# A change to a kernel

A Trainium2 kernel in Tile for eight cores. Each change is traced through the code before it is run; then its result is given, and at the end why.

## The inputs

From the reference program:

~~~python
kernel_name = 'mk_conv_seq_d1_conv_nhwc768_a02469'
_drawn_inputs = setup_float32
def setup_float32(seed: int = 0):
    np.random.seed(seed)
    _w = jnp.asarray
    def _rec_inputs():
        import jax
        import jax.numpy as jnp
        _gk = jax.random.key(0)
        x = -4.65e-05 + 0.9999 * jax.random.normal(jax.random.fold_in(_gk, 1), (4, 128, 128, 768), jnp.float32)
        return x
    x = _rec_inputs()
    def _L0_conv_setup():
        import jax, jax.numpy as jnp
        import numpy as np
        NUM_HEADS = 8
        HIDDEN_SIZE = 768
        BLOCK = HIDDEN_SIZE // NUM_HEADS
        FACTOR = 1
        LAMBDA = 0.01
        FRACTION = 1.0
        SCALE = 0.02
        def softshrink(x, lambd):
            return jnp.where(x > lambd, x - lambd, jnp.where(x < -lambd, x + lambd, jnp.zeros_like(x)))
        key = jax.random.key(0)
        k = jax.random.split(key, 5)
        B, H, W = (4, 128, 128)
        x = jax.random.normal(k[0], (B, H, W, HIDDEN_SIZE), dtype=jnp.float32)
        w1 = SCALE * jax.random.normal(k[1], (2, NUM_HEADS, BLOCK, BLOCK * FACTOR), dtype=jnp.float32)
        b1 = SCALE * jax.random.normal(k[2], (2, NUM_HEADS, BLOCK * FACTOR), dtype=jnp.float32)
        w2 = SCALE * jax.random.normal(k[3], (2, NUM_HEADS, BLOCK * FACTOR, BLOCK), dtype=jnp.float32)
        b2 = SCALE * jax.random.normal(k[4], (2, NUM_HEADS, BLOCK), dtype=jnp.float32)
        return {'x': x, 'w1': w1, 'b1': b1, 'w2': w2, 'b2': b2}
    _L0_conv_all = _L0_conv_setup()
    _L0_conv_in = {k: v for k, v in _L0_conv_all.items() if k in ('w1', 'b1', 'w2', 'b2', )}
    del _L0_conv_all
    return {
        "x": x,
        "L0_conv_w1": _L0_conv_in["w1"],
        "L0_conv_b1": _L0_conv_in["b1"],
        "L0_conv_w2": _L0_conv_in["w2"],
        "L0_conv_b2": _L0_conv_in["b2"],
    }
def setup_float32(seed=0):
    import zlib
    import numpy as np
    out = dict(_drawn_inputs(seed))
    spreads = {}
    factors = {'L0_conv_b1': 200.0, 'L0_conv_b2': 200.0}
    for name, (base, spread) in spreads.items():
        noise = np.random.default_rng([zlib.crc32(name.encode()), seed]).standard_normal(out[name].shape)
        drawn = base * np.exp(spread * noise) if base else spread * noise
        out[name] = jnp.asarray(drawn.astype(out[name].dtype))
    for name, factor in factors.items():
        out[name] = (out[name] * factor).astype(out[name].dtype)
    return out
def setup_inputs():
    return {k: jnp.asarray(v).astype(jnp.bfloat16) for k, v in setup_float32(0).items()}
~~~

## The kernel

This version passes the check below.

~~~python
from contextlib import nullcontext
from functools import partial
import numpy as np
import ml_dtypes
from concourse import mybir, bass
from concourse.libnrt import PhysicalAddress, get_dma_mask_from_physical, logical_to_physical_core_id
FP = mybir.dt.float32
BF = mybir.dt.bfloat16
ACT = mybir.ActivationFunctionType
OP = mybir.AluOpType
EN = mybir.EngineType
LAM = 0.01
CW, NB = 4, 5
YS = 194
DBF = (0, 1, 2, 4, 5, 7, 8, 10)
ELAG = 2
NA, KB, BLEAD, CLEAD = 10, 8, 5, 12
NCH = 4 * (128 // CW)
def input_shard_spec():
    ax = ("core_a", "core_b", "hbm")
    return {
        "x": (None, None, None, ax),
        "L0_conv_w1": (None, ax, None, None),
        "L0_conv_b1": (None, ax, None),
        "L0_conv_w2": (None, ax, None, None),
        "L0_conv_b2": (None, ax, None),
    }
def _tables():
    n = np.arange(128)
    k = np.arange(65)
    th = 2 * np.pi * np.outer(n, k) / 128
    c, s = np.cos(th), np.sin(th)
    fa = np.concatenate([c, s[:, 1:64]], 1)
    fb = np.concatenate([c, -s], 1)
    fc = np.concatenate([-s, -c], 1)
    slots = [0, 64]
    for j in range(1, 64):
        slots += [j, 128 - j]
    slots = np.array(slots)
    td = 2 * np.pi * np.outer(slots, n) / 128
    dc, ds = np.cos(td), np.sin(td)
    kws = list(range(1, 64)) + [0, 64]
    a = np.array([2.0] * 63 + [1.0, 1.0])[:, None]
    te = 2 * np.pi * np.outer(np.array(kws), n) / 128
    e = np.concatenate([a * np.cos(te), -2 * np.sin(te[:63])], 0) / (128 * 128)
    return np.concatenate([fa, fb, fc, dc, ds, e, np.eye(128), -fc], 1).astype(np.float32)
def kernel(tc, ins, outs):
    nc = tc.nc
    out = outs[0]
    x = ins["x"]
    tab = _tables()
    ncol = tab.shape[1]
    tabd = nc.inline_tensor(tab.astype(ml_dtypes.bfloat16), name="dft_tables")
    lam = np.zeros((31, 192), np.float32)
    lhi = np.float32(ml_dtypes.bfloat16(LAM))
    lam[0] = lhi
    lam[1] = np.float32(LAM) - lhi
    lamd = nc.inline_tensor(lam.astype(ml_dtypes.bfloat16), name="lam_rows")
    bb = np.zeros((32, 2), np.float32)
    bb[0:3, 0] = 1.0
    bbd = nc.inline_tensor(bb, name="bias_rows")
    spid = nc.sync.partition_id()
    with (
        tc.sbuf_pool(name="const", bufs=1) as cp,
        tc.sbuf_pool(name="xp", bufs=4) as xp,
        tc.sbuf_pool(name="big", bufs=1) as bp,
        tc.sbuf_pool(name="asmp", bufs=1) as ap,
        tc.tile_pool(name="ps", bufs=4, space=bass.MemoryType.PSUM) as pp,
    ):
        xts = [None] * 4
        def load_x(b):
            xts[b] = xp.tile([128, 128, 96], BF, name="xt")
            nc.sync.dma_start(out=xts[b][:], in_=x[b])
        load_x(0)
        ft = cp.tile([128, ncol], BF, name="ft")
        nc.scalar.dma_start(out=ft[:], in_=tabd[:, :])
        FA = ft[:, 0:128]
        FB = ft[:, 128:258]
        FC = ft[:, 258:388]
        DC = ft[:, 388:516]
        DS = ft[:, 516:644]
        FE = ft[:, 644:772]
        ident = ft[:, 772:900]
        FN = ft[:, 900:1030]
        w1 = cp.tile([128, 3, 128], BF, name="w1")
        w2 = cp.tile([128, 2, 192], BF, name="w2")
        bst = cp.tile([128, 2], BF, name="bst")
        bias = cp.tile([128, 2], FP, name="bias")
        m2l = cp.tile([128, 1], FP, name="m2l")
        wz = cp.tile([128, 512], BF, name="wz", tag="s", bufs=4)
        nc.vector.memset(wz[:], 0.0)
        psw = pp.tile([128, 2, 512], FP, name="ps")
        for i in range(34):
            nc.tensor.matmul(psw[:, 0, :], lhsT=wz[:, 0:128], rhs=wz[:], start=True, stop=True)
        nc.vector.memset(w1[:], 0.0)
        nc.vector.memset(w2[:], 0.0)
        nc.vector.memset(bias[:], 0.0)
        nc.vector.memset(m2l[:], -2 * LAM)
        W1, W2, B1, B2 = (ins["L0_conv_" + n] for n in ("w1", "w2", "b1", "b2"))
        nc.scalar.dma_start(out=w1[:96, 0:2, :96], in_=W1[:, 0].rearrange("r i o -> i r o"))
        nc.scalar.dma_start(out=w2[:96, 0, :].rearrange("p (r o) -> p r o", r=2), in_=W2[:, 0].rearrange("r i o -> i r o"))
        nc.scalar.dma_start(out=w2[96:97, 0, :].rearrange("p (r o) -> p r o", r=2), in_=B2[:, 0:1].rearrange("r h o -> h r o"))
        nc.scalar.dma_start(out=w2[97:128, 0, :], in_=lamd[:, :])
        with nc.allow_non_contiguous_dma("bias"):
            nc.scalar.dma_start(out=bst[:96, :], in_=B1[:, 0].rearrange("r o -> o r"))
        nc.scalar.dma_start(out=bias[96:128, :], in_=bbd[:, :])
        load_x(1)
        load_x(2)
        load_x(3)
        nc.vector.tensor_copy(bias[:96, :], bst[:96, :])
        nc.scalar.mul(w1[:96, 2, :96], w1[:96, 1, :96], -1.0)
        nc.scalar.mul(w2[:96, 1, 0:96], w2[:96, 0, 96:192], -1.0)
        nc.scalar.copy(w2[:96, 1, 96:192], w2[:96, 0, 0:96])
        load = {"a": 0.0, "v": 0.0}
        def pick(n):
            ta, tv = 0.833 * n + 60, 1.04 * n + 75
            if load["a"] + ta <= load["v"] + tv:
                load["a"] += ta
                return True
            load["v"] += tv
            return False
        def evac(o, i, n):
            if pick(n):
                nc.scalar.copy(o, i)
            else:
                nc.vector.tensor_copy(o, i)
        def level():
            m = max(load.values())
            load["a"] = load["v"] = m
        def make_g(b):
            xt = xts[b]
            Gf = bp.tile([128, 128 * 96 + 32], BF, name="G", tag="P")
            nc.vector.memset(Gf[:, 12288:12320], 0.0)
            G = Gf[:, 0:12288].rearrange("p (k c) -> p k c", c=96)
            def stage_a(c0):
                ps = pp.tile([128, 8, 128], FP, name="ps")
                for c in range(8):
                    nc.tensor.matmul(ps[:, c, :], lhsT=xt[:, :, c0 + c], rhs=FA, start=True, stop=True)
                evac(G[:, :, c0:c0 + 8].rearrange("p k c -> p c k"), ps[:], 1024)
            return Gf, [partial(stage_a, c0) for c0 in range(0, 96, 8)]
        def unit(b, Gf, cc):
            xt = xts[b]
            Z = bp.tile([128, 128, 2, 65], BF, name="Z", tag="Q")
            Zp = Z[:].rearrange("p (t s) r k -> p s t (r k)", s=2)
            def gl(k):
                return Gf[:, k * 96:k * 96 + 128]
            def stage_b(g):
                ps = pp.tile([128, 2, 512], FP, name="ps")
                if g == 0:
                    nc.tensor.matmul(ps[:, 0, 0:130], lhsT=gl(0), rhs=FB, start=True, stop=True)
                    nc.tensor.matmul(ps[:, 0, 130:260], lhsT=gl(64), rhs=FB, start=True, stop=True)
                    evac(Z[:96, 0:2].rearrange("p s r k -> p s (r k)"), ps[:96, 0, 0:260].rearrange("p (s k) -> p s k", s=2), 260)
                    return
                j0 = 3 * g - 2
                if g >= 17:
                    for t in range(3):
                        j = j0 + t
                        lo, hi = ps[:, 0, 130 * t:130 * t + 130], ps[:, 1, 130 * t:130 * t + 130]
                        nc.tensor.matmul(lo, lhsT=gl(j), rhs=FB, start=True, stop=False)
                        nc.tensor.matmul(hi, lhsT=gl(j), rhs=FB, start=True, stop=False)
                        nc.tensor.matmul(lo, lhsT=gl(64 + j), rhs=FC, start=False, stop=True)
                        nc.tensor.matmul(hi, lhsT=gl(64 + j), rhs=FN, start=False, stop=True)
                    for h in range(2):
                        evac(Zp[:96, h, j0:j0 + 3], ps[:96, h, 0:390].rearrange("p (t k) -> p t k", t=3), 390)
                    return
                for t in range(3):
                    j = j0 + t
                    nc.tensor.matmul(ps[:, 0, 130 * t:130 * t + 130], lhsT=gl(j), rhs=FB, start=True, stop=True)
                    nc.tensor.matmul(ps[:, 1, 130 * t:130 * t + 130], lhsT=gl(64 + j), rhs=FC, start=True, stop=True)
                rb = cp.tile([128, 2, 3, 130], BF, name="rb", tag="s", bufs=4)
                evac(rb[:96].rearrange("p s t k -> p s (t k)"), ps[:96, :, 0:390], 780)
                nc.vector.tensor_tensor(Zp[:96, 0, j0:j0 + 3], rb[:96, 0], rb[:96, 1], op=OP.add)
                nc.vector.tensor_tensor(Zp[:96, 1, j0:j0 + 3], rb[:96, 0], rb[:96, 1], op=OP.subtract)
                load["v"] += 2 * (0.52 * 390 + 70)
            def relu_evac(o, i, r, m):
                if pick(m):
                    nc.scalar.activation(o, i, ACT.Relu, bias=bias[:, r:r + 1], scale=1.0)
                else:
                    nc.vector.tensor_scalar(o, i, bias[:, r:r + 1], 0.0, op0=OP.add, op1=OP.max)
            def stage_c1a(s0):
                ps = pp.tile([128, 2, 512], FP, name="ps")
                c1_mm(ps, Z[:96, s0:s0 + 7, 0, :], Z[:96, s0:s0 + 7, 1, :], 455)
                for r in range(2):
                    relu_evac(Z[:, s0:s0 + 7, r, :], ps[:, r, 0:455].rearrange("p (s w) -> p s w", w=65), r, 455)
            def c1_mm(ps, zr, zi, m):
                nc.tensor.matmul(ps[:, 0, 0:m], lhsT=w1[:96, 0, :], rhs=zr, start=True, stop=False)
                nc.tensor.matmul(ps[:, 0, 0:m], lhsT=w1[:96, 2, :], rhs=zi, start=False, stop=True)
                nc.tensor.matmul(ps[:, 1, 0:m], lhsT=w1[:96, 0, :], rhs=zi, start=True, stop=False)
                nc.tensor.matmul(ps[:, 1, 0:m], lhsT=w1[:96, 1, :], rhs=zr, start=False, stop=True)
            nc1 = 0
            for nb in range(22):
                stage_b(nb)
                while nc1 < NA - 2 and nb >= BLEAD + 2 * nc1:
                    stage_c1a(7 * nc1)
                    nc1 += 1
            while nc1 < NA:
                stage_c1a(7 * nc1)
                nc1 += 1
            level()
            def stage_c1b(kws):
                ps = pp.tile([128, 2, 512], FP, name="ps")
                n = len(kws)
                m = (128 - 7 * NA) * n
                ks = slice(kws[0], kws[-1] + 1, kws[1] - kws[0])
                c1_mm(ps, Z[:96, 7 * NA:128, 0, ks], Z[:96, 7 * NA:128, 1, ks], m)
                for r in range(2):
                    relu_evac(Z[:, 7 * NA:128, r, ks], ps[:, r, 0:m].rearrange("p (s w) -> p s w", w=n), r, m)
            groups = [list(range(1 + 4 * g, min(5 + 4 * g, 64))) for g in range(16)] + [[0, 64]]
            cgroups = [list(range(k, min(k + KB, 64))) for k in range(1, 64, KB)] + [[0, 64]]
            Y = bp.tile([128, 96, YS], BF, name="Y", tag="P")
            ytmp = cp.tile([128, 96, 2], BF, name="ytmp", bufs=2)
            def stage_c2(g):
                kws = groups[g]
                ps = pp.tile([128, 4, 256], FP, name="ps")
                n = len(kws)
                for t, kw in enumerate(kws):
                    nc.tensor.matmul(ps[:, t, 0:192], lhsT=Z[:, :, 0, kw], rhs=w2[:, 0, :], start=True, stop=False)
                    nc.tensor.matmul(ps[:, t, 0:192], lhsT=Z[:, :, 1, kw], rhs=w2[:, 1, :], start=False, stop=True)
                k0 = kws[0]
                u = cp.tile([128, 4, 192], BF, name="u", tag="s", bufs=4)
                pv = ps[:, 0:n, 0:192]
                uv = u[:, 0:n, :]
                nc.scalar.activation(uv, pv, ACT.Relu, bias=-2 * LAM, scale=1.0)
                load["a"] += 0.833 * 192 * n + 60
                hyb = load["a"] + 690 < load["v"]
                if hyb:
                    v = cp.tile([128, 4, 192], BF, name="v", tag="s", bufs=4)
                    nc.scalar.activation(v[:, 0:n, :], pv, ACT.Relu, scale=-1.0)
                    load["a"] += 0.833 * 192 * n + 60
                for r in range(2):
                    rs = slice(96 * r, 96 * r + 96)
                    if g < 16:
                        d = Y[:, :, 64 + 65 * r + k0:64 + 65 * r + k0 + n]
                    else:
                        d = Y[:, :, 128:130] if r == 0 else ytmp[:]
                    uc = uv[:, :, rs].rearrange("p k c -> p c k")
                    if hyb:
                        nc.vector.tensor_tensor(d, uc, v[:, 0:n, rs].rearrange("p k c -> p c k"), op=OP.subtract)
                    else:
                        nc.vector.scalar_tensor_tensor(d, in0=pv[:, :, rs].rearrange("p k c -> p c k"), scalar=0.0, in1=uc, op0=OP.min, op1=OP.add)
                    load["v"] += 1.04 * 96 * n + 70
                if g < 16:
                    nc.vector.tensor_scalar(Y[:, :, k0 - 1:k0 - 1 + n], Y[:, :, 129 + k0:129 + k0 + n], -1.0, None, op0=OP.mult)
                else:
                    nc.vector.tensor_scalar(Y[:, :, 63:65], ytmp[:], -1.0, None, op0=OP.mult)
                load["v"] += 0.26 * 96 * n + 70
            nc1 = 0
            for g in range(17):
                while nc1 < len(cgroups) and KB * nc1 < 4 * g + 4 + CLEAD:
                    stage_c1b(cgroups[nc1])
                    nc1 += 1
                stage_c2(g)
            T = bp.tile([128, 96, 128], BF, name="T", tag="Q")
            def stage_d(g):
                c0 = 6 * g
                Tg = T[:, c0:c0 + 6, :]
                if g in DBF:
                    ps = pp.tile([128, 2, 512], FP, name="ps")
                    pv = ps[:, :, 0:390].rearrange("p h (t k) -> p h t k", k=130)
                    for t in range(6):
                        nc.tensor.matmul(pv[:, 0 if t < 3 else 1, t % 3, 0:65], lhsT=Y[:, c0 + t, 65:193], rhs=DC[:, 0:65], start=True, stop=True)
                    for t in range(6):
                        nc.tensor.matmul(pv[:, 0 if t < 3 else 1, t % 3, 65:130], lhsT=Y[:, c0 + t, 0:128], rhs=DS[:, 0:65], start=True, stop=True)
                    rb = cp.tile([128, 6, 2, 65], BF, name="rb", tag="s", bufs=4)
                    evac(rb[:].rearrange("p (h t) r k -> p h (t r k)", h=2), ps[:, :, 0:390], 780)
                    nc.vector.tensor_tensor(Tg[:, :, 0:65], rb[:, :, 0, :], rb[:, :, 1, :], op=OP.add)
                    nc.vector.tensor_tensor(Tg[:, :, 127:64:-1], rb[:, :, 0, 1:64], rb[:, :, 1, 1:64], op=OP.subtract)
                    load["v"] += 2 * (0.52 * 390 + 70)
                else:
                    ps = pp.tile([128, 8, 128], FP, name="ps")
                    for c in range(6):
                        nc.tensor.matmul(ps[:, c, :], lhsT=Y[:, c0 + c, 65:193], rhs=DC, start=True, stop=False)
                        nc.tensor.matmul(ps[:, c, :], lhsT=Y[:, c0 + c, 0:128], rhs=DS, start=False, stop=True)
                    evac(Tg, ps[:, 0:6, :], 768)
            def stage_e(g, w0, wn):
                nch = 1024 // wn
                c0 = nch * g
                ps = pp.tile([128, nch, wn], FP, name="ps")
                ws = slice(w0, w0 + wn)
                xv = xt[:, ws, c0:c0 + nch].rearrange("p w c -> p c w")
                hc = nch // 2
                onpe = w0 == 0 and c0 + nch == 96
                for h in range(2):
                    ident_h = onpe and h == 1
                    if ident_h:
                        nc.tensor.matmul(ps[:, hc:nch, :], lhsT=ident, rhs=xv[:, hc:nch, :], start=True, stop=False)
                    for c in range(hc * h, hc * h + hc):
                        nc.tensor.matmul(ps[:, c, :], lhsT=T[:, c0 + c, :], rhs=FE[:, ws], start=not ident_h, stop=not ident_h or c == nch - 1)
                if onpe:
                    nc.vector.tensor_tensor(xv[:, 0:hc, :], ps[:, 0:hc, :], xv[:, 0:hc, :], op=OP.add)
                    nc.scalar.copy(xv[:, hc:nch, :], ps[:, hc:nch, :])
                    load["v"] += 600
                    load["a"] += 490
                else:
                    nc.vector.tensor_tensor(xv, ps[:], xv, op=OP.add)
                    load["v"] += 1140
            wn = 32 if b == 0 else 64
            nch = 1024 // wn
            ne = 0
            for g in range(16):
                stage_d(g)
                if nch * (ne + 1) <= 96 and 6 * (g + 1 - ELAG) >= nch * (ne + 1):
                    stage_e(ne, 0, wn)
                    ne += 1
            while nch * ne < 96:
                stage_e(ne, 0, wn)
                ne += 1
            level()
            send(b, cc, 0, wn)
            if b == 0:
                for g in range(3):
                    stage_e(g, 32, 32)
                send(b, cc, 32, 64)
            nxt, todo = make_g(b + 1) if b < 3 else (None, [])
            for g in range(6):
                for f in todo[2 * g:2 * g + 2]:
                    f()
                stage_e(g, 64, 64)
            level()
            send(b, cc, 64, 128)
            return nxt
        it = [0]
        last = [None]
        ring = [ap.tile([128, CW, 768], BF, name=f"ring{s}") for s in range(NB)]
        def send(b, cc, wa, wb):
            xt = xts[b]
            for w0 in range(wa, wb, CW):
                i = it[0]
                it[0] += 1
                s = i % NB
                asm = ring[s]
                got, free, loc = cc.sems[s], cc.sems[NB + s], cc.sems[2 * NB + i % 2]
                with tc.issue_after(last[0].ins) if last[0] is not None else nullcontext():
                  for arm in tc.SwitchCoreId([EN.Pool], n=128):
                    me = arm.logical % 8
                    if me == 0:
                        if i == 0:
                            cc.wait_entry_barrier(synchronizes=[])
                        fwds = [
                            get_dma_mask_from_physical(arm.pa.phys, PhysicalAddress.from_phys(logical_to_physical_core_id(arm.logical - me + r)).phys)
                            for r in range(1, 8)
                        ]
                        nloc = sum(f.bit_count() for f in fwds)
                        if i >= NB + 2:
                            cc.wait_inc(loc, nloc, block_collective=True)
                        tot = 0
                        for r in range(1, 8):
                            peer = PhysicalAddress.from_phys(logical_to_physical_core_id(arm.logical - me + r))
                            mask = get_dma_mask_from_physical(peer.phys, arm.pa.phys)
                            tot += mask.bit_count()
                            if i >= NB:
                                cc.remote_sem_update(
                                    free, local_sem=loc, pid=peer.pnc, routing_id=peer.rid,
                                    dma_engine_mask=fwds[r - 1],
                                    release=[asm[:, :, 96:]] if r == 1 else [],
                                )
                        if i >= NB and i == NCH - 1:
                            cc.wait_inc(cc.sems[2 * NB + (i - 1) % 2], nloc, block_collective=True)
                            cc.wait_inc(loc, nloc, block_collective=True)
                        cc.wait_inc(got, tot, acquire=[asm[:, :, 96:]])
                    else:
                        dst = PhysicalAddress.from_phys(logical_to_physical_core_id(arm.logical - me))
                        if i >= NB:
                            cc.wait_inc(free, get_dma_mask_from_physical(dst.phys, arm.pa.phys).bit_count(), block_collective=True)
                        pieces = [
                            (
                                [bass.Src(xt[:, w0 + w, :])],
                                [bass.Dst(asm[:, w, me * 96:me * 96 + 96], rid=dst.rid, pnc=dst.pnc, write_sem=got.sem)],
                            )
                            for w in range(CW)
                        ]
                        cc.remote_dma_fused([bass.RemoteDMATransfer(dma_engine_mask=get_dma_mask_from_physical(arm.pa.phys, dst.phys), pieces=pieces)])
                last[0] = tc.keep_in_program_order(nc.gpsimd.tensor_copy(asm[:, :, 0:96], xt[:, w0:w0 + CW, :]))
                with tc.If(spid == 0):
                    nc.sync.dma_start(out=out[b, :, w0:w0 + CW, :], in_=asm[:])
        with tc.collective(replica_groups=[list(range(8))], shared_outs=[r[:, :, 96:] for r in ring], sems=2 * NB + 2) as cc:
            Gf, todo = make_g(0)
            for f in todo:
                f()
            for b in range(4):
                Gf = unit(b, Gf, cc)
~~~

## The check

Each version is built for the chip and then run in the instruction-level simulator with its race detector on. The run must end, and the outputs must be finite and agree with the reference within bounds. A version can fail by a data race, a semaphore race, a deadlock, NaN or inf, wrong values, a read of memory that it has not written, or a refusal by the build. The simulator fills memory that was never written with NaN and refuses most reads of bytes that still belong to an earlier tile. Tile gives a tile its slot at its first write; tiles of one tag take their slots in the order in which the code first writes them, while other ready work may be reordered; a deadlock over slots is found when the kernel is built.

## Change 1, to the kernel above

~~~diff
--- before.py
+++ after.py
@@ -14,7 +14,8 @@
 YS = 194
 DBF = (0, 1, 2, 4, 5, 7, 8, 10)
 ELAG = 2
-NA, KB, BLEAD, CLEAD = 10, 8, 5, 12
+NA, KB, BLEAD, CLEAD = 10, 8, 5, 8
+NS = 2
 NCH = 4 * (128 // CW)
 def input_shard_spec():
     ax = ("core_a", "core_b", "hbm")
@@ -127,17 +128,29 @@
         def level():
             m = max(load.values())
             load["a"] = load["v"] = m
-        def make_g(b):
+        def a_group(b, c0, dst, split=False):
             xt = xts[b]
+            ps = pp.tile([128, 8, 128], FP, name="ps")
+            for c in range(8):
+                nc.tensor.matmul(ps[:, c, :], lhsT=xt[:, :, c0 + c], rhs=FA, start=True, stop=True)
+            dv = dst.rearrange("p k c -> p c k")
+            if split:
+                nc.scalar.copy(dv[:, 0:4, :], ps[:, 0:4, :])
+                nc.vector.tensor_copy(dv[:, 4:8, :], ps[:, 4:8, :])
+                load["a"] += 490
+                load["v"] += 600
+            else:
+                evac(dv, ps[:], 1024)
+        def make_g(b, side):
             Gf = bp.tile([128, 128 * 96 + 32], BF, name="G", tag="P")
             nc.vector.memset(Gf[:, 12288:12320], 0.0)
             G = Gf[:, 0:12288].rearrange("p (k c) -> p k c", c=96)
-            def stage_a(c0):
-                ps = pp.tile([128, 8, 128], FP, name="ps")
-                for c in range(8):
-                    nc.tensor.matmul(ps[:, c, :], lhsT=xt[:, :, c0 + c], rhs=FA, start=True, stop=True)
-                evac(G[:, :, c0:c0 + 8].rearrange("p k c -> p c k"), ps[:], 1024)
-            return Gf, [partial(stage_a, c0) for c0 in range(0, 96, 8)]
+            n = 0
+            if side is not None:
+                n = NS
+                nc.vector.tensor_copy(G[:, :, 0:8 * n], side)
+                load["v"] += 0.26 * 1024 * n + 70
+            return Gf, [partial(a_group, b, 8 * g, G[:, :, 8 * g:8 * g + 8], g == 11) for g in range(n, 12)]
         def unit(b, Gf, cc):
             xt = xts[b]
             Z = bp.tile([128, 128, 2, 65], BF, name="Z", tag="Q")
@@ -208,6 +221,7 @@
             groups = [list(range(1 + 4 * g, min(5 + 4 * g, 64))) for g in range(16)] + [[0, 64]]
             cgroups = [list(range(k, min(k + KB, 64))) for k in range(1, 64, KB)] + [[0, 64]]
             Y = bp.tile([128, 96, YS], BF, name="Y", tag="P")
+            Yd = Y[:, :, 63:193].rearrange("p c (r k) -> p c r k", r=2)
             ytmp = cp.tile([128, 96, 2], BF, name="ytmp", bufs=2)
             def stage_c2(g):
                 kws = groups[g]
@@ -217,40 +231,40 @@
                     nc.tensor.matmul(ps[:, t, 0:192], lhsT=Z[:, :, 0, kw], rhs=w2[:, 0, :], start=True, stop=False)
                     nc.tensor.matmul(ps[:, t, 0:192], lhsT=Z[:, :, 1, kw], rhs=w2[:, 1, :], start=False, stop=True)
                 k0 = kws[0]
-                u = cp.tile([128, 4, 192], BF, name="u", tag="s", bufs=4)
+                u = cp.tile([128, 96, 2, 4], BF, name="u", tag="s", bufs=4)
                 pv = ps[:, 0:n, 0:192]
-                uv = u[:, 0:n, :]
-                nc.scalar.activation(uv, pv, ACT.Relu, bias=-2 * LAM, scale=1.0)
+                pc = pv.rearrange("p k (r c) -> p c r k", r=2)
+                uv = u[:, :, :, 0:n]
+                nc.scalar.activation(uv.rearrange("p c r k -> p k r c"), pv.rearrange("p k (r c) -> p k r c", r=2), ACT.Relu, bias=-2 * LAM, scale=1.0)
                 load["a"] += 0.833 * 192 * n + 60
-                hyb = load["a"] + 690 < load["v"]
-                if hyb:
-                    v = cp.tile([128, 4, 192], BF, name="v", tag="s", bufs=4)
-                    nc.scalar.activation(v[:, 0:n, :], pv, ACT.Relu, scale=-1.0)
-                    load["a"] += 0.833 * 192 * n + 60
-                for r in range(2):
-                    rs = slice(96 * r, 96 * r + 96)
-                    if g < 16:
-                        d = Y[:, :, 64 + 65 * r + k0:64 + 65 * r + k0 + n]
-                    else:
-                        d = Y[:, :, 128:130] if r == 0 else ytmp[:]
-                    uc = uv[:, :, rs].rearrange("p k c -> p c k")
-                    if hyb:
-                        nc.vector.tensor_tensor(d, uc, v[:, 0:n, rs].rearrange("p k c -> p c k"), op=OP.subtract)
-                    else:
-                        nc.vector.scalar_tensor_tensor(d, in0=pv[:, :, rs].rearrange("p k c -> p c k"), scalar=0.0, in1=uc, op0=OP.min, op1=OP.add)
-                    load["v"] += 1.04 * 96 * n + 70
                 if g < 16:
-                    nc.vector.tensor_scalar(Y[:, :, k0 - 1:k0 - 1 + n], Y[:, :, 129 + k0:129 + k0 + n], -1.0, None, op0=OP.mult)
-                else:
-                    nc.vector.tensor_scalar(Y[:, :, 63:65], ytmp[:], -1.0, None, op0=OP.mult)
-                load["v"] += 0.26 * 96 * n + 70
+                    nc.vector.scalar_tensor_tensor(Yd[:, :, :, k0 + 1:k0 + 1 + n], in0=pc, scalar=0.0, in1=uv, op0=OP.min, op1=OP.add)
+                    load["v"] += 1.04 * 192 * n + 70
+                    src, dst = Y[:, :, 129 + k0:129 + k0 + n], Y[:, :, k0 - 1:k0 - 1 + n]
+                else:
+                    for r, d in enumerate((Y[:, :, 128:130], ytmp[:])):
+                        nc.vector.scalar_tensor_tensor(d, in0=pc[:, :, r, :], scalar=0.0, in1=uv[:, :, r, :], op0=OP.min, op1=OP.add)
+                        load["v"] += 1.04 * 96 * n + 70
+                    src, dst = ytmp[:], Y[:, :, 63:65]
+                if g < 15 and load["a"] + 0.833 * 96 * n + 60 < load["v"]:
+                    nc.scalar.mul(dst, src, -1.0)
+                    load["a"] += 0.833 * 96 * n + 60
+                else:
+                    nc.vector.tensor_scalar(dst, src, -1.0, None, op0=OP.mult)
+                    load["v"] += 0.26 * 96 * n + 70
             nc1 = 0
             for g in range(17):
-                while nc1 < len(cgroups) and KB * nc1 < 4 * g + 4 + CLEAD:
+                while nc1 < len(cgroups) and (nc1 < 2 or KB * nc1 < 4 * g + 4 + CLEAD):
                     stage_c1b(cgroups[nc1])
                     nc1 += 1
                 stage_c2(g)
-            T = bp.tile([128, 96, 128], BF, name="T", tag="Q")
+            Tf = bp.tile([128, 96 * 128 + NS * 1024], BF, name="T", tag="Q")
+            T = Tf[:, 0:12288].rearrange("p (c h) -> p c h", h=128)
+            side = None
+            if b < 3:
+                side = Tf[:, 12288:].rearrange("p (k c) -> p k c", c=8 * NS)
+                for g in range(NS):
+                    a_group(b + 1, 8 * g, side[:, :, 8 * g:8 * g + 8])
             def stage_d(g):
                 c0 = 6 * g
                 Tg = T[:, c0:c0 + 6, :]
@@ -311,10 +325,14 @@
                 for g in range(3):
                     stage_e(g, 32, 32)
                 send(b, cc, 32, 64)
-            nxt, todo = make_g(b + 1) if b < 3 else (None, [])
-            for g in range(6):
-                for f in todo[2 * g:2 * g + 2]:
-                    f()
+            nxt, todo = make_g(b + 1, side) if b < 3 else (None, [])
+            ne = 0
+            for g, f in enumerate(todo):
+                f()
+                if g % 2 == 1 and ne < 4:
+                    stage_e(ne, 64, 64)
+                    ne += 1
+            for g in range(ne, 6):
                 stage_e(g, 64, 64)
             level()
             send(b, cc, 64, 128)
@@ -374,7 +392,7 @@
                 with tc.If(spid == 0):
                     nc.sync.dma_start(out=out[b, :, w0:w0 + CW, :], in_=asm[:])
         with tc.collective(replica_groups=[list(range(8))], shared_outs=[r[:, :, 96:] for r in ring], sems=2 * NB + 2) as cc:
-            Gf, todo = make_g(0)
+            Gf, todo = make_g(0, None)
             for f in todo:
                 f()
             for b in range(4):
~~~

### Trace

1. The hunks, in order.
 - Constants: `CLEAD` goes from 12 to 8, and `NS = 2` is new.
 - `a_group` replaces `stage_a`. It takes a destination and an optional `split`, and touches `ps`, `xts[b]`, and G or the side area.
 - `make_g(b, side)` copies a side area into channels 0:16 of G (tag "P") and returns 10 or 12 closures.
 - `Yd` is a new view of `Y[:, :, 63:193]`.
 - `stage_c2`: `u` becomes `[128, 96, 2, 4]` (tag "s"), tile `v` goes, the two per-`r` vector operations become one for `g < 16`, and the negation may run on ScalarE.
 - The c1b loop gains `nc1 < 2 or`.
 - `Tf` (tag "Q") is T plus 2048 elements, and two `a_group` calls for batch b+1 precede `stage_d`.
 - The tail loop interleaves the closures with `stage_e` differently, and the first `make_g` gets `None`.
 - No semaphore line changes.

2. Space. Z takes 128*2*65*2 = 33280 bytes per partition. `Tf` takes (12288 + 2048)*2 = 28672, so the "Q" slot keeps its size. `u` takes 96*2*4*2 = 1536 bytes, equal to the old 4*192*2. The largest tile of tag "s" is `rb` at 1560. Nothing grows.

3. Side shapes. `Tf[:, 12288:]` holds 2048 elements; `"p (k c) -> p k c", c=8 * NS` gives k=128, c=16. For g=0 and g=1 the destinations are `side[:, :, 0:8]` and `side[:, :, 8:16]`. Rearranged to `p c k` they are `[128, 8, 128]`, matching `ps`. Both halves are written before `nc.vector.tensor_copy(G[:, :, 0:8 * n], side)`, whose two sides are `[128, 128, 16]`.

4. Is every byte of G written before stage_b? With a side, n=2 and the closures cover g=2 to 11, channels 16 to 95; the copy covers 0 to 15. With `None`, g=0 to 11 covers all. The last read is `gl(127)`, elements 12192 to 12319, whose last 32 come from the memset. For b=3, `side` stays `None`, the tail of `Tf` is neither written nor read, and `todo` is empty. No unwritten byte is read.

5. Does `a_group(b + 1, ...)` read the right x? The argument selects `xts[b+1]`, filled by `load_x(1)` to `load_x(3)` before the units begin. `stage_e` in unit b writes only `xts[b]`, so the DFT sees unmodified data.

6. Can the earlier first write of `Tf` close a slot cycle? Tag "Q" runs Z(b), Tf(b), Z(b+1). The first write of `Tf` is now the evacuation of the side group. It needs Z(b) released, hence the last c2 matmuls, all earlier in the code. Those need Y, whose slot G(b) left after stage_b.
 G(b+1) needs Y(b) released, which means all 16 `stage_d` calls, also earlier. The side copy then reads a live `Tf`. `Tf` is released after the last `stage_e(5, 64, 64)`, and Z(b+1) is first written in the next unit. Every edge points backward in the code.

7. PSUM. The two side groups take ordinary slots among four two-bank "ps" slots. Their evacuation may wait for Z's release, which depends on earlier c2 tiles, not on later ones. The split group reads `ps[:, 0:4, :]` on ScalarE and `ps[:, 4:8, :]` on VectorE. Four rows of 128 fp32 are 2048 bytes, exactly one bank each. The Trainium skill's PSUM page makes a collision a matter of one bank and quadrant, so these reads do not meet.

8. Tail loop for b=0 to 2: ten closures. After g=1, 3, 5, 7 come `stage_e(0..3)`; g=8 and 9 follow, then `stage_e(4)` and `stage_e(5)`. For b=3 the second loop runs 0 to 5. Each w block is finished once before `send(b, cc, 64, 128)`.

9. The `Yd` indices. Element `[r, k0+1+t]` is Y column 63 + 65r + k0 + 1 + t = 64 + 65r + k0 + t, the old destination. First trip k0=1: columns 65:69 and 130:134. Middle trip g=7, k0=29: 93:97 and 158:162. Last, g=15, k0=61, n=3: 125:128 and 190:193, where the slice ends at 65, in range. Columns 128:130 and 63:65 still come from g=16. The negation maps 129+k0 to k0-1 as before.

10. The arithmetic. `u` is written as k, r, c through a rearranged view and read as c, r, k; both views name the same elements. For n=3 and n=2 only the slots `0:n` are written and read. The sum is still `min(pv, 0) + relu(pv - 2*LAM)`. The removed `hyb` branch computed the same quantity from `v`; no other line reads `v`.

11. Operand legality. The new VectorE call has three operands of three free dims, with n=4:
 - output steps 194, 65, 1;
 - `pc` steps 1, 96, 256;
 - `uv` steps 8, 4, 1, which folds.

 Neither the output nor `pc` folds to two dims. Is that too many for `scalar_tensor_tensor`? The Trainium skill's DVE operand page gives a layout of three 3-D patterns for tensor_tensor and says that it has no immediate, while this call carries `scalar=0.0`. The layout that this opcode uses is not stated, so a doubt stays: an encoding of fewer dims would be refused at the build. The Trainium skill's SBUF page describes the general operand as a 4-D tensor layout, with the partition count held apart, so three free dims fit that. Only one input is in PSUM, as the PSUM page demands. The ScalarE activation has three free dims on each side, with bf16 to SBUF. This doubt is not closed, only left unproven.

12. The negation on ScalarE. `nc.scalar.mul(dst, src, -1.0)` reads columns written by VectorE just before and writes disjoint columns; Tile derives the wait from the tile accesses. Both are SBUF bf16, and a sign change is exact.

13. The c1b lead. At g=0, 0 and 8 are below 12, so two groups run, k 1 to 16. At g=1, 16 < 16 fails, and k 5 to 8 is in group 0. At g=2, 16 < 20 adds group 2. At g=14, 64 < 68 adds `[0, 64]` before g=16 reads it. At g=15, k 61 to 63 lies in group 7, emitted at g=12 (56 < 60). No c2 call reads a column before its c1b.

14. Collective code. The `send` order, ring slots and counters are untouched. The side copy is a VectorE instruction, so the Pool queue held by `issue_after` gains nothing.

15. Weighing. The data flow, slot order, banks and indices close. The riskiest new access is the three-dim `scalar_tensor_tensor` of step 11; nothing printed forbids it, and the index match of step 9 settles its values. The newly shared `Tf` side area closes through step 6. The forecast is a pass, with a refused operand pattern as the chief alternative.

Verdict before the run: it passes the check (chance of passing: 70 in 100).

### Result

The version was refused by the build.

~~~text
AssertionError: scalar_tensor_tensor: in0 lowers to [[1024, 128], [1, 96], [96, 2], [256, 4]], which has 3 free dimensions of more than one element; the compiler back end takes at most two besides the partition dimension (contiguous dimensions merge: slice or rearrange the operand so that they do, or issue one scalar_tensor_tensor per outer index) (the compiler back end: "ScalarTensorTensor instruction requires 2D or 3D inputs")
~~~

## Trying a fix

Step 11 named this call and left its doubt open. The message's in0 is `pc`: partition row, then steps 1, 96 and 256 with counts 96, 2 and 4; two free dimensions are allowed. A repair must drop r from each call, as the g=16 branch does, `Yd` being kept.

~~~diff
--- before.py
+++ after.py
@@ -239,6 +239,7 @@
                 load["a"] += 0.833 * 192 * n + 60
                 if g < 16:
-                    nc.vector.scalar_tensor_tensor(Yd[:, :, :, k0 + 1:k0 + 1 + n], in0=pc, scalar=0.0, in1=uv, op0=OP.min, op1=OP.add)
-                    load["v"] += 1.04 * 192 * n + 70
+                    for r in range(2):
+                        nc.vector.scalar_tensor_tensor(Yd[:, :, r, k0 + 1:k0 + 1 + n], in0=pc[:, :, r, :], scalar=0.0, in1=uv[:, :, r, :], op0=OP.min, op1=OP.add)
+                        load["v"] += 1.04 * 96 * n + 70
                     src, dst = Y[:, :, 129 + k0:129 + k0 + n], Y[:, :, k0 - 1:k0 - 1 + n]
                 else:
~~~

With r fixed, `in0` has steps 1 and 256, `uv` steps 8 and 1, the output steps 194 and 1: two free dimensions each, at n=4 and n=3 alike. Each call writes the former columns of its r. The ScalarE activation was already traced before the refused call. No tile grows and the slot order stays. The remaining risk is a later fault in the side area or the tail loop, which the refusal hid; steps 4, 6 and 8 speak against it. Chance of passing: 88 in 100.

The patched version passed the check.

The run confirms that one call per `r` builds and that the whole version passes, in the simulator and not on a chip. The patch cures the fault for the check: the refused operands are gone and the same elements are computed. It gives up only the fusing of both `r` into one VectorE instruction. The try said that a repair must drop `r`, which is too strict: one call per k, with c and `r` kept, would also leave at most two free dimensions in each operand. The side area and the tail loop passed along with it, but no run tested either alone.

## Why change 1 failed

The rule comes from the message: the compiler back end takes at most two free dimensions of more than one element for `scalar_tensor_tensor`, and dimensions merge only where they are contiguous. Before the change, each call took a single `r`, through `pv[:, :, rs].rearrange("p k c -> p c k")`, so only c and k remained.

On a chip. The build refuses this version, so no program exists and nothing reaches a chip.

The trace in hindsight. Step 11 was at the exact place and did the arithmetic: it found that the output and `pc` do not fold to two dimensions and asked whether that is too many. It then leaned on the general 4-D tensor layout of the SBUF page, although a general operand layout does not show what one opcode accepts, and step 15 turned the open doubt into "nothing printed forbids it".

The removed lines gave a hint: the earlier call kept two free dimensions and was issued once per `r`. That hint is not proof. The DVE operand page's three 3-D patterns could not settle it either: step 11 rightly noted that they belong to a layout without an immediate. The message states the limit for this opcode.

Step 11 also says of `uv` that it folds, which is true for the n=4 that it takes: all three free dimensions merge into one. For g=15, n=3, r and k do not merge (4 is not 3*1), but c and r do (8 = 2*4), so two free dimensions remain and `uv` is within the limit.

The forecast of the try had the rest right: no later fault showed in the patched version.

To carry over. When a change alters the operands of a `scalar_tensor_tensor`, for instance by fusing a loop over an outer index into one call, write each operand's step and count pairs, merge only contiguous ones, and check that at most two free dimensions of more than one element remain. A general operand layout does not settle what a single instruction accepts.
